# A change to a kernel

A Trainium2 kernel in Tile for eight cores. Each change is traced through the code before it is run; then its result is given, and at the end why.

## The inputs

From the reference program:

~~~python
kernel_name = 'mk_macaron_d1_jaxref_r8_1ec511'
~~~

The reference program's inputs, by name, type and shape, before any split over the cores:

~~~text
L0_attn_x: bfloat16 [2, 512, 512]
L0_attn_norm_w: bfloat16 [512]
L0_attn_in_proj_w: bfloat16 [18560, 512]
L0_attn_conv_w: bfloat16 [10240, 4]
L0_attn_conv_b: bfloat16 [10240]
L0_attn_dt_bias: bfloat16 [128]
L0_attn_A_log: bfloat16 [128]
L0_attn_Dp: bfloat16 [128]
L0_attn_gnorm_w: bfloat16 [8192]
L0_attn_out_proj_w: bfloat16 [512, 8192]
L0_ffn_A: bfloat16 [8, 16, 512]
L0_ffn_B: bfloat16 [8, 512, 16]
L0_ffn_Wr: bfloat16 [8, 512]
L0_ffn_br: bfloat16 [8]
~~~

## The kernel

This version passes the check below. Parts that the changes do not touch are left out, as marked.

~~~python
import ml_dtypes
import numpy as np
from concourse import bass, mybir
BF = mybir.dt.bfloat16
F16 = mybir.dt.float16
F32 = mybir.dt.float32
ACT = mybir.ActivationFunctionType
ALU = mybir.AluOpType
AX = mybir.AxisListType
GROUPS = [list(range(8))]
EPS = 1e-5
NEG = -30000.0
A_FLOOR = -75.0
NRAW = 6
NREP = 5
def input_shard_spec():
    m = ("core_a", "core_b", "hbm")
    return {
        "L0_attn_x": (None, m, None),
        "L0_attn_dt_bias": (m,),
        "L0_attn_A_log": (m,),
        "L0_attn_Dp": (m,),
        "L0_attn_gnorm_w": (m,),
        "L0_attn_out_proj_w": (None, m),
    }
def _tables():
    t = {}
    t["ident"] = np.eye(128).astype(ml_dtypes.bfloat16)
    t["idr"] = np.repeat(np.eye(32), 4, axis=0).astype(ml_dtypes.bfloat16)
    t["ident16"] = np.eye(128).astype(np.float16)
    k = np.arange(128)
    t["tri"] = (k[:, None] <= k[None, :]).astype(np.float32)
    t["mask"] = (k[None, :] >= k[:, None]).astype(ml_dtypes.bfloat16)
    mv = np.zeros((128, 16, 128), np.float16)
    for p in range(2):
        for h in range(16):
            mv[p * 16 + h, h, :] = 1
    half = np.arange(64)
    mv[64:, :, :] = np.where((k // 2)[None, :] < half[:, None], NEG, 0.0).astype(np.float16)[:, None, :]
    t["mv"] = mv.reshape(128, 2048)
    st = np.zeros((128, 128), np.float16)
    st[32:64] = 1
    st[64:] = ((k // 2)[None, :] == half[:, None]).astype(np.float16)
    t["st"] = st
    sel = np.zeros((128, 4, 64), np.float32)
    for e in range(4):
        sel[k, e, e * 16 + k % 16] = 1
    rsel = np.zeros((128, 128), np.float32)
    pick = np.zeros((128, 64), np.float32)
    for tok in range(64):
        row = tok // 16 * 32 + tok % 16
        rsel[64 + tok, row] = 1
        pick[row, tok] = 1
    t["pick"] = pick
    t["pad"] = np.concatenate([rsel, pick, -pick], axis=1).astype(ml_dtypes.bfloat16)
    t["sel"] = sel.reshape(128, 256).astype(ml_dtypes.bfloat16)
    return t
def kernel(tc, ins, outs):
# ... lines 59 to 62 left out
    out = outs[0]
    tabs = {n: nc.inline_tensor(v, name=f"tab_{n}") for n, v in _tables().items()}
    with (
        tc.sbuf_pool(name="const", bufs=1) as cp,
        tc.tile_pool(name="dram", bufs=1, space=bass.MemoryType.DRAM) as dp,
        tc.psum_pool(name="psum", bufs=2) as pp,
    ):
        def ps_mm():
            return pp.tile([128, 512], F32, tag="mm", name="mm")
        def ps_tp(dt=BF, shape=(128, 1024)):
            return pp.tile(list(shape), dt, tag="tp", name="tp")
        def ps_q():
            return pp.tile([128, 512], F32, tag="q", name="q", bufs=4)
        early = tc.sbuf_pool(name="early", bufs=1)
        ep = early.__enter__()
        x0 = cp.tile([128, 512], BF, name="x0")
        nc.sync.dma_start(out=x0[:], in_=x_in[:, :, :].rearrange("b t d -> (b t) d"))
        an = ep.tile([128, 512], BF, name="an")
        nc.sync.dma_start(out=an[:], in_=ins["L0_ffn_A"][:, :, :].rearrange("h r d -> (h r) d"))
        bnat = ep.tile([128, 4, 8, 16], BF, name="bnat")
        for q in range(4):
            nc.sync.dma_start(
                out=bnat[:, q],
                in_=ins["L0_ffn_B"][:, q * 128 : (q + 1) * 128, :].rearrange("h p r -> p h r"),
            )
        pid = nc.sync.partition_id()
        ident = cp.tile([128, 128], BF, name="ident")
        nc.scalar.dma_start(out=ident[:], in_=tabs["ident"][:, :])
        wrn = ep.tile([8, 512], BF, name="wrn")
        nc.scalar.dma_start(out=wrn[:], in_=ins["L0_ffn_Wr"][:, :])
        nc.scalar.preload_act_table_set("natural_log_exp_and_others")
        br_b = cp.tile([128, 8], BF, name="br_b")
        nc.gpsimd.dma_start(out=br_b[:], in_=ins["L0_ffn_br"][:].partition_broadcast(128))
        nwb = ep.tile([128, 512], BF, name="nwb")
        nc.gpsimd.dma_start(out=nwb[:], in_=ins["L0_attn_norm_w"][:].partition_broadcast(128))
        dtb = cp.tile([128, 16], F32, name="dtb")
        nc.gpsimd.dma_start(out=dtb[:], in_=ins["L0_attn_dt_bias"][:].partition_broadcast(128))
        alog = cp.tile([128, 16], F32, name="alog")
        nc.gpsimd.dma_start(out=alog[:], in_=ins["L0_attn_A_log"][:].partition_broadcast(128))
        wdn = ep.tile([16, 512], BF, name="wdn")
        nc.sync.dma_start(out=wdn[:], in_=w_in[bass.ds(pid * 16 + 18432, 16), :])
        wn = []
        wn78 = cp.tile([128, 4, 2, 512], BF, tag="big", name="wn78")
        def load_w(pr):
            t = wn78[:, pr - 7] if pr > 6 else ep.tile([128, 2, 512], BF, name=f"wn{pr}")
            wn.append(t)
            if pr == 0:
                nc.sync.dma_start(out=t[:, 0], in_=w_in[bass.ds(pid * 128 + 16384, 128), :])
                return nc.sync.dma_start(out=t[:, 1], in_=w_in[bass.ds(pid * 128 + 17408, 128), :])
            base = 8192 + (pr - 1) * 256 if pr < 5 else (pr - 5) * 256
            return nc.sync.dma_start(
                out=t if pr > 6 else t[:], in_=w_in[bass.ds(pid * 1024 + base, 256), :].rearrange("(j p) d -> p j d", p=128)
            )
        for pr in range(7):
            load_w(pr)
            if pr == 4:
                tri = cp.tile([128, 128], F32, name="tri")
                nc.sync.dma_start(out=tri[:], in_=tabs["tri"][:, :])
        eps = cp.tile([128, 1], F32, name="eps")
        nc.vector.memset(eps[:], EPS)
        eps2 = cp.tile([128, 1], F32, name="eps2")
        nc.vector.memset(eps2[:], EPS * EPS)
        one = cp.tile([128, 1], F32, name="one")
        nc.vector.memset(one[:], 1.0)
        onebf = cp.tile([128, 1], BF, name="onebf")
        nc.vector.memset(onebf[:], 1.0)
        ones = cp.tile([128, 128], F32, name="ones")
        nc.gpsimd.memset(ones[:], 1.0)
        onesb = cp.tile([128, 128], BF, name="onesb")
        nc.gpsimd.memset(onesb[:], 1.0)
        zeros = cp.tile([128, 128], BF, name="zeros")
        nc.gpsimd.memset(zeros[:], 0.0)
        E = mybir.EngineType
        sched = tc.manual_schedule(engines={E.PE, E.Activation, E.DVE, E.SP})
        sched.__enter__()
        def small(shape, name, dt=F32):
            return cp.tile(shape, dt, tag=f"sm_{name}", name=name, bufs=1)
        awt = cp.tile([128, 4, 136], BF, name="awt")
        bf8 = cp.tile([128, 512], BF, name="bf8")
# ... lines 142 to 193 left out
        wT = cp.tile([128, 4, 2320], BF, tag="wT", name="wT")
        def w_dt():
            tp = pp.tile([128, 1024], BF, tag="q", name="wtp", bufs=4)
            for k in range(4):
                nc.tensor.transpose(tp[:, k * 16 : (k + 1) * 16], wdn[:, k * 128 : (k + 1) * 128], ident[0:16, 0:16])
            nc.scalar.copy(wT[:, :, 2304:2320], tp[:, 0:64].rearrange("p (k c) -> p k c", k=4))
        def w_pair(pr, act, later=False):
            tp = pp.tile([128, 1024], BF, tag="q", name="wtp", bufs=4)
            tv = tp[:].rearrange("p (k c) -> p k c", k=4)
            for jj in range(2):
                for k in range(4):
                    nc.tensor.transpose(
                        tv[:, k, jj * 128 : (jj + 1) * 128], wn[pr][:, jj, k * 128 : (k + 1) * 128], ident[:]
                    )
            def evac():
                (nc.scalar.copy if act else nc.vector.tensor_copy)(wT[:, :, pr * 256 : (pr + 1) * 256], tv)
            return evac if later else evac()
        woT = cp.tile([128, 8, 512], BF, name="woT")
        def w_out_pair(kk):
            tp = pp.tile([128, 1024], BF, tag="q", name="wtp", bufs=4)
# ... lines 214 to 226 left out
        def ln_stats(parts, r, key=""):
            s6 = small([128, 2, 6], "s6" + key)[:, 0 : len(parts)]
            mv2 = small([128, 2], "mv2" + key)
            for i, part in enumerate(parts):
                nc.vector.bn_stats(s6[r, i], part)
            nc.vector.bn_aggr(mv2[r], s6[r])
            return mv2
        def rsqrt(src, r, name, **kw):
            ln = small([128, 1], "l" + name)
            rt = small([128, 1], name)
            nc.scalar.activation(ln[r], src, ACT.Ln, **kw)
            nc.scalar.activation(rt[r], ln[r], ACT.Exp, scale=-0.5)
            return rt
# ... lines 240 to 255 left out
        tp = pp.tile([128, 1024], BF, tag="mm", name="mm")
# ... lines 257 to 268 left out
        po = ps_mm()
        nc.tensor.matmul(po[:], ident[:], x0[:], start=True, stop=False)
        w_dt()
        tp = ps_tp()
        nc.tensor.transpose(tp[:, 0:128], low[:], ident[:])
        lt = small([128, 128], "lt", BF)
        nc.vector.tensor_copy(lt[:], tp[:, 0:128])
        nc.tensor.matmul(po[:], lt[:], bf8[:], start=False, stop=True)
        w0 = w_pair(0, True, later=True)
        mv2 = ln_stats([po[:]], full)
        h = ep.tile([128, 512], BF, name="h")
        s = rsqrt(mv2[:, 1:2], full, "s", scale=1.0 + EPS, bias=eps2[:])
        diag = ep.tile([128, 128], BF, name="diag")
        nc.scalar.activation(diag[:], ident[:], ACT.Copy, scale=s[:])
        for i in range(2):
            sl = slice(i * 256, (i + 1) * 256)
            nc.vector.scalar_tensor_tensor(
                out=h[:, sl], in0=po[:, sl], scalar=mv2[:, 0:1], in1=nwb[:, sl], op0=ALU.subtract, op1=ALU.mult
            )
        w1 = w_pair(1, True, later=True)
        hmine = cp.tile([128, 2, 4, 64], BF, name="hmine")
        for i in range(2):
            tp = ps_tp(F32, (128, 512))
            for k in range(2):
                kk = 2 * i + k
                nc.tensor.matmul(
                    tp[:, k * 128 : (k + 1) * 128], h[:, kk * 128 : (kk + 1) * 128], diag[:], start=True, stop=True
                )
            trigger = (nc.scalar.copy if i else nc.vector.tensor_copy)(
                hmine[:, :, 2 * i : 2 * i + 2, :].rearrange("p b k t -> p k b t"),
                tp[:, 0:256].rearrange("p (k b t) -> p k b t", k=2, b=2),
# ... lines 300 to 303 left out
        w_pair(3, False)
        rstd = rsqrt(mv2[:, 1:2], full, "rstd", bias=eps[:])
        rp = small([128, 1], "rp")
        nc.vector.tensor_scalar(out=rp[:], in0=rstd[:], scalar1=1.0, scalar2=None, op0=ALU.add)
        rm = small([128, 1], "rm")
        nc.vector.tensor_scalar(
            out=rm[:], in0=rstd[:], scalar1=mv2[:, 0:1], scalar2=-1.0, op0=ALU.mult, op1=ALU.mult
        )
        res = cp.tile([128, 512], F32, name="res")
        nc.vector.tensor_scalar(
            out=res[:], in0=po[:], scalar1=rp[:], scalar2=rm[:], op0=ALU.mult, op1=ALU.add
        )
        w_pair(4, True)
        w_pair(5, False)
        trigger = trigger.ins
        def after_gather(dma):
            tc.add_manual_dep(
                dma.ins,
                trigger.name,
                mybir.DependencyInfo(mybir.DependencyClass.Sync, mybir.DependencyReason.DATA),
                reason="the gather goes first on the DMA engines",
            )
        def gtab(shape, dt, name, src, rows=slice(0, 128), pool=None):
            t = (pool or cp).tile(shape, dt, name=name)
            after_gather(nc.sync.dma_start(out=t[rows], in_=src))
            return t
        sttab = gtab([128, 128], F16, "sttab", tabs["st"][:, :])
        mktab = gtab([128, 128], F16, "mktab", tabs["mv"][64:128, 0:128], slice(64, 128))
        mvboth = cp.tile([128, 2, 16, 128], F16, tag="mv", name="mvboth")
        mvs = [mvboth[:, i] for i in range(2)]
        for t in mvs:
            after_gather(nc.sync.dma_start(out=t[0:32], in_=tabs["mv"][0:32, :].rearrange("p (h i) -> p h i", h=16)))
        mvtab = gtab(
            [64, 16, 128], F16, "mvtab", tabs["mv"][0:32, :].rearrange("p (h i) -> p h i", h=16), slice(32, 64)
        )
        ident16 = gtab([128, 128], F16, "ident16", tabs["ident16"][:, :])
        st = cp.tile([128, 8, 128], F16, name="st")
        for pr in range(7, 9):
            after_gather(load_w(pr))
        hT = cp.tile([128, 2, 8, 4, 64], BF, tag="hT", name="hT")
        with tc.collective(replica_groups=GROUPS, shared_outs=[hT[:]], sems=8) as cc:
            for b in range(2):
                inc = cc.remote_dma_broadcast_einops(
                    hT[:, b], hmine[:, b], remote_sem=cc.sems[b], repeat="R p k t -> S p R k t"
                )
            for b in range(2):
                cc.wait_inc(cc.sems[b], inc, acquire=[hT[:, b]])
        res_hi = cp.tile([128, 512], BF, name="res_hi")
        nc.gpsimd.tensor_copy(res_hi[64:128], res[64:128])
        res_lo = cp.tile([128, 512], BF, name="res_lo")
        nc.gpsimd.tensor_tensor(out=res_lo[64:128], in0=res[64:128], in1=res_hi[64:128], op=ALU.subtract)
        nega = cp.tile([128, 16], F32, name="nega")
        nc.scalar.activation(nega[:], alog[:], ACT.Exp)
        raws = []
        for i in range(NRAW):
            t = cp.tile([128, 515], BF, name=f"raw{i}")
            nc.gpsimd.memset(t[:, 0:3], 0.0)
            raws.append(t)
        nc.gpsimd.tensor_copy(st[:], sttab[:].unsqueeze(1).to_broadcast([128, 8, 128]))
        for t in mvs:
            nc.gpsimd.tensor_copy(t[64:128], mktab[64:128].unsqueeze(1).to_broadcast([64, 16, 128]))
        def dt_chain():
            pd = ps_mm()
            for q in range(8):
                b, c = divmod(q, 4)
                for hh in range(2):
                    for k in range(4):
                        nc.tensor.matmul(
                            pd[hh * 64 : (hh + 1) * 64, q * 16 : (q + 1) * 16],
                            hT[:, b, 2 * c + hh, k, :],
                            wT[:, k, 2304:2320],
                            start=k == 0,
                            stop=k == 3,
                        )
            pdv = pd[:, 0:128].rearrange("p (q h) -> p q h", q=8)
            z = dtile("dz")
            nc.vector.tensor_tensor(out=z[:], in0=pdv, in1=dtb[:].unsqueeze(1).to_broadcast([128, 8, 16]), op=ALU.add)
            az = dtile("daz")
            nc.scalar.activation(az[:], z[:], ACT.Abs)
            nc.scalar.activation(az[:], az[:], ACT.Exp, scale=-1.0)
            nc.scalar.activation(az[:], az[:], ACT.Ln, bias=one[:])
            yield
            dtv = dtile("dtv")
            nc.vector.scalar_tensor_tensor(out=dtv[:], in0=z[:], scalar=0.0, in1=az[:], op0=ALU.max, op1=ALU.add)
            av = dtile("av")
            nc.vector.tensor_tensor(
                out=av[:], in0=dtv[:], in1=nega[:].unsqueeze(1).to_broadcast([128, 8, 16]), op=ALU.mult
            )
            nc.vector.tensor_scalar(out=av[:], in0=av[:], scalar1=-1.0, scalar2=A_FLOOR, op0=ALU.mult, op1=ALU.max)
            lndt = dtile("lndt")
            nc.vector.tensor_scalar(out=lndt[:], in0=dtv[:], scalar1=1e-18, scalar2=None, op0=ALU.max)
            nc.scalar.activation(lndt[:], lndt[:], ACT.Ln)
            yield
            pc = ps_tp(F32, (128, 512))
            avf = av[:].rearrange("p q h -> p (q h)")
            nc.tensor.matmul(pc[:, 0:128], tri[:], avf, start=True, stop=True)
            nc.tensor.matmul(pc[:, 128:256], ones[:], avf, start=True, stop=True)
            pcv = pc[:, 0:256].rearrange("p (s q h) -> p s q h", s=2, q=8)
            yield
            acs = dtile("acs")
            nc.vector.tensor_copy(acs[:], pcv[:, 0])
            jp = dtile("jp")
            nc.vector.tensor_tensor(out=jp[:], in0=lndt[:], in1=acs[:], op=ALU.subtract)
            pk = wp.tile([128, 8, 64], F16, name="pk")
            nc.vector.tensor_copy(pk[:, :, 0:16], jp[:])
            nc.vector.tensor_tensor(out=pk[:, :, 16:32], in0=jp[:], in1=pk[:, :, 0:16], op=ALU.subtract)
            nc.vector.tensor_copy(pk[:, :, 32:48], acs[:])
            nc.vector.tensor_tensor(out=pk[:, :, 48:64], in0=acs[:], in1=pk[:, :, 32:48], op=ALU.subtract)
            ei = dtile("ei", BF)
            nc.scalar.activation(ei[:], acs[:], ACT.Exp)
            nc.scalar.activation(dA[:], pcv[:, 1], ACT.Exp)
            nc.vector.tensor_tensor(out=dec[:], in0=jp[:], in1=pcv[:, 1], op=ALU.add)
            yield
            tpe = ps_tp()
            for q in range(8):
                nc.tensor.transpose(tpe[0:16, q * 128 : (q + 1) * 128], ei[:, q, :], ident[:])
            tpk = [pp.tile([128, 1024], F16, tag="q", name="tpk", bufs=4) for _ in range(2)]
            for q in range(8):
                nc.tensor.transpose(tpk[q // 4][0:64, (q % 4) * 128 : (q % 4 + 1) * 128], pk[:, q, :], ident16[:])
            for i in range(2):
                sl = slice(i * 4, i * 4 + 4)
                nc.scalar.copy(ipT[32:64, sl], tpk[i][32:64, 0:512].rearrange("p (q j) -> p q j", q=4))
                i, sl = 1 - i, slice(4 - i * 4, 8 - i * 4)
                nc.vector.tensor_copy(st[0:32, sl], tpk[i][0:32, 0:512].rearrange("p (q j) -> p q j", q=4))
            nc.scalar.activation(dec[:], dec[:], ACT.Exp)
            eT = wp.tile([128, 16, 128], BF, tag="E", name="eT", bufs=3)[0:16, 0:8]
            nc.scalar.copy(eT[:], tpe[0:16, :].rearrange("p (q j) -> p q j", q=8))
            nc.sync.dma_start(out=e_d[:, :, :].rearrange("q h i -> h q i"), in_=eT[:])
        def rhs_h(k, b):
            return hT[:, b, :, k, :]
        def in_proj(j, b, ps):
            for k in range(4):
                nc.tensor.matmul(
                    ps[:].rearrange("p (r t) -> p r t", r=8),
                    wT[:, k, j * 128 : (j + 1) * 128],
                    rhs_h(k, b),
                    start=k == 0,
                    stop=k == 3,
                )
            return ps
        raw_d = {}
        count = [0]
        def pre_conv(j, b, act=False):
            ps = in_proj(j, b, ps_mm())
            raw = raws[count[0] % NRAW]
            count[0] += 1
            (nc.scalar.copy if act else nc.vector.tensor_copy)(raw[:, 3:515], ps[:])
            d = dp.tile([32, 4, 515], BF, name=f"raw_d{j}_{b}")
            nc.sync.dma_start(out=d[:, :, :].rearrange("c g t -> g c t"), in_=raw[:])
            raw_d[j, b] = d
        reps = {}
        def load_rep(j, b):
            d = raw_d[j, b][:, :, :]
            t = wp.tile([128, 2060], BF, tag="rep", name="rep", bufs=NREP)
            nc.sync.dma_start(
                out=t[:, 0:2057], in_=bass.AP(d.tensor, d.offset, [[2060, 32], [1, 4], [1, 2057]])
            )
            reps[j, b] = t
        def conv(j, b, dst):
            ps = ps_mm()
            t = reps[j, b]
            for g in range(4):
                nc.tensor.matmul(
                    ps[g * 32 : (g + 1) * 32, :],
                    dg[:, j * 4 + g, :],
                    t[:, g * 515 : g * 515 + 512],
                    start=True,
                    stop=True,
                )
            nc.scalar.activation(dst, ps[:], ACT.Silu, bias=cb[:, j : j + 1])
        bcT = cp.tile([128, 2, 2, 512], BF, name="bcT")
        btok = cp.tile([128, 2, 3, 128], BF, name="btok")
        cbm = cp.tile([128, 2, 4, 128], BF, name="cbm")
        def bc_stage(b):
            tp = ps_tp()
            for c in range(3):
                nc.tensor.transpose(tp[:, c * 128 : (c + 1) * 128], bcT[:, b, 0, c * 128 : (c + 1) * 128], ident[:])
            nc.vector.tensor_copy(btok[:, b], tp[:, 0:384].rearrange("p (c n) -> p c n", c=3))
            ps = ps_tp(F32, (128, 512))
            for c in range(4):
                sl = slice(c * 128, (c + 1) * 128)
                nc.tensor.matmul(ps[:, sl], bcT[:, b, 0, sl], bcT[:, b, 1, sl], start=True, stop=True)
            nc.vector.tensor_tensor(
                out=cbm[:, b],
                in0=ps[:].rearrange("p (c i) -> p c i", c=4),
                in1=mask[:].unsqueeze(1).to_broadcast([128, 4, 128]),
                op=ALU.mult,
            )
        hidT = [cp.tile([128, 512], BF, name=f"hidT{j}") for j in range(8)]
        hid = [cp.tile([128, 4, 1024], BF, tag="hid0", name="hid0")]
        sg = [cp.tile([128, 8, 512], BF, tag="sg0", name="sg0")]
        def hid_tok(j, b):
            tp = ps_tp()
            for c in range(4):
                nc.tensor.transpose(tp[:, c * 128 : (c + 1) * 128], hidT[j][:, c * 128 : (c + 1) * 128], ident[:])
            nc.vector.tensor_copy(
                hid[b][:, :, j * 128 : (j + 1) * 128], tp[:, 0:512].rearrange("p (c n) -> p c n", c=4)
            )
        def gate(j, b):
            ps = in_proj(10 + j, b, ps_mm() if b else ps_q())
            nc.scalar.activation(
                sg[b][:, j].rearrange("p (t r i) -> p r t i", r=8, t=4),
                ps[:].rearrange("p (r t i) -> p r t i", r=8, t=4),
                ACT.Silu,
            )
        M = [[None] * 4, [None] * 4]
        Cs = [[None] * 4, [None] * 4]
        prev = [[[None, None] for _ in range(4)] for _ in range(2)]
        hs_of = {}
        def seg_rows(q):
            nc.vector.tensor_tensor(
                out=mvs[q % 2][32:64],
                in0=mvtab[32:64],
                in1=ipT[32:64, q].unsqueeze(1).to_broadcast([32, 16, 128]),
                op=ALU.mult,
            )
        def seg(q):
            b, c = divmod(q, 4)
            m = wp.tile([128, 16, 128], BF, tag="M", name="M", bufs=8)
            M[b][c] = m
            for n in range(4):
                ps = ps_q()
                nc.tensor.matmul(ps[:], st[:, q, :], mvs[q % 2][:, n * 4 : (n + 1) * 4, :], start=True, stop=True)
                nc.scalar.activation(m[:, n * 4 : (n + 1) * 4, :], ps[:].rearrange("p (h i) -> p h i", h=4), ACT.Exp)
        def mask_cb(b, c):
            m = M[b][c]
            nc.vector.tensor_tensor(
                out=m[:], in0=m[:], in1=cbm[:, b, c].unsqueeze(1).to_broadcast([128, 16, 128]), op=ALU.mult
            )
        def scaled_c_load(b, c):
            e = wp.tile([128, 16, 128], BF, tag="E", name="E", bufs=3)
            nc.sync.dma_start(out=e[:], in_=e_d[4 * b + c].partition_broadcast(128))
            Cs[b][c] = e
        def scaled_c(b, c, eng=None):
            e = Cs[b][c]
            (eng or nc.vector).tensor_tensor(
                out=e[:],
                in0=e[:],
                in1=bcT[:, b, 1, c * 128 : (c + 1) * 128].unsqueeze(1).to_broadcast([128, 16, 128]),
                op=ALU.mult,
            )
        def state_scale(b, c, n):
            hs = wp.tile([128, 8, 64], BF, tag="hs", name="hs", bufs=3)
            hs_of[b, c, n] = hs
            nc.gpsimd.tensor_tensor(
                out=hs[:],
                in0=hid[b][:, c, n * 512 : (n + 1) * 512].rearrange("p (h e) -> p h e", h=8),
                in1=dec[:, 4 * b + c, n * 8 : (n + 1) * 8].unsqueeze(2).to_broadcast([128, 8, 64]),
                op=ALU.mult,
            )
        def state(b, c, n):
            if c > 0:
                t = wp.tile([128, 8, 64], BF, tag="pvt", name="pvt", bufs=2)
                nc.gpsimd.tensor_tensor(
                    out=t[:],
                    in0=prev[b][c][n][:].rearrange("p (h e) -> p h e", h=8),
                    in1=dA[:, 4 * b + c, n * 8 : (n + 1) * 8].unsqueeze(2).to_broadcast([128, 8, 64]),
                    op=ALU.mult,
                )
            pv = wp.tile([128, 512], BF, tag=f"prev{n}", name="prev", bufs=3)
            ps = ps_q()
            nc.tensor.matmul(
                ps[:], btok[:, b, c], hs_of[b, c, n][:].rearrange("p h e -> p (h e)"), start=True, stop=True
            )
            if c == 0:
                nc.vector.tensor_copy(pv[:], ps[:])
            else:
                nc.vector.tensor_tensor(
                    out=pv[:], in0=ps[:], in1=t[:].rearrange("p h e -> p (h e)"), op=ALU.add
                )
            prev[b][c + 1][n] = pv
        sq = {}
        def ymix(b, j):
            y = ps_q()
            for c in range(4):
                for kind in range(2 if c else 1):
                    for hh in range(2):
                        hd = 2 * j + hh
                        o = y[hh * 64 : (hh + 1) * 64, c * 128 : (c + 1) * 128]
                        cols = slice(hd * 64, (hd + 1) * 64)
                        if kind:
                            lhs = prev[b][c][j // 4][:, (hd % 8) * 64 : (hd % 8 + 1) * 64]
                        else:
                            lhs = hid[b][:, c, cols]
                        rhs = (M[b][c], Cs[b][c])[kind]
                        nc.tensor.matmul(o, lhs, rhs[:, hd, :], start=kind == 0, stop=kind == (1 if c else 0))
            yd = wp.tile([128, 512], BF, tag="yd", name="yd", bufs=2)
            nc.vector.scalar_tensor_tensor(
# ... lines 592 to 599 left out
        def square(b, j):
            t = wp.tile([128, 512], BF, tag="sq", name="sq", bufs=3)
            nc.scalar.activation(t[:], sg[b][:, j], ACT.Square)
            sq[b, j] = t
        def sumsq(b, j, pq):
            if j == 0:
                nc.tensor.matmul(pq[:, 0:4], zeros[:], zeros[:, 0:4], start=True, stop=False)
            for tt in range(4):
                nc.tensor.matmul(
                    pq[:, tt : tt + 1],
                    sq[b, j][:, tt * 128 : (tt + 1) * 128],
                    onesb[:, 0:1],
                    start=False,
                    stop=j == 7 and tt == 3,
                )
        def tok(t, j, tt):
            return t[:, j, tt * 128 : (tt + 1) * 128]
        def rms(pq):
            lr = small([128, 4], "lr")
            rr = small([128, 4], "rr")
            nc.scalar.activation(lr[:], pq[:, 0:4], ACT.Ln, scale=1.0 / 1024, bias=eps[:])
            nc.scalar.activation(rr[:], lr[:], ACT.Exp, scale=-0.5)
            return rr
        def exchange(rb, send, stream):
            with tc.collective(replica_groups=GROUPS, shared_outs=[rb], sems=1, stream=stream) as cc:
                (rs,) = cc.sems
                inc = cc.remote_dma_broadcast_einops(
                    rb, send, remote_sem=rs, rearrange="R (S i) t f -> S (R i) t f"
                )
                cc.wait_inc(rs, inc, acquire=[rb])
        def final_last(x2, ps_out):
# ... lines 631 to 633 left out
            h0 = slice(0, 256)
            def residual(dst, rows, sl):
                for i, part in enumerate((res_hi, res_lo)):
                    for hf in range(2):
                        nc.tensor.matmul(
                            dst[hf][rows, h0], sl, part[64:128, cols[hf]], start=i == 0, stop=False
                        )
            def ranks(dst, hf):
                for e in range(4):
                    nc.tensor.matmul(
                        dst[hf][r, h0], sel[:, e, :], rall[:, 1, e, cols[hf]], start=False, stop=False
                    )
# ... lines 646 to 673 left out
            pv = ps_mm()
            nc.tensor.matmul(pv[r, 0:1], pick[:], mv2[:, 1:2], start=True, stop=True)
            rstd = rsqrt(pv[r, 0:1], r, "rstdf", bias=eps[r])
            pl = ps_tp(F32, (128, 512))
            for k in range(4):
                nc.tensor.matmul(pl[r, 0:136], zt[:, k], awt[:, k, :], start=k == 0, stop=k == 3)
            low = ffn_low(pl, rstd, 0, 64, "f")
            ranks(xo, 1)
            tp = ps_tp()
            nc.tensor.transpose(tp[:, 0:64], low[r], ident[r, r])
            lt = small([128, 64], "ltf", BF)
            nc.vector.tensor_copy(lt[:], tp[:, 0:64])
            for hf in range(2):
                nc.tensor.matmul(xo[hf][r, h0], lt[:], bf8[:, cols[hf]], start=False, stop=True)
            fs = small([64, 2, 256], "fsf", BF)
            nc.vector.tensor_copy(fs[:, 0], xo[0][r, h0])
            nc.scalar.copy(fs[:, 1], xo[1][r, h0])
            fp = cp.tile([64, 2, 8, 256], BF, tag="hid0", name="fp")
            with tc.collective(replica_groups=GROUPS, shared_outs=[fp[:]], sems=2, stream="f1") as cc:
# ... lines 693 to 698 left out
            for hf in range(2):
                nc.sync.dma_start(out=out[1, :, cols[hf]].rearrange("(r p) f -> p r f", p=64), in_=fp[:, hf])
        x2 = res
        fsend = cp.tile([128, 512], BF, name="fsend")
        def final(b):
            r = slice(b * 64, (b + 1) * 64)
            ps = ps_tp(F32, (128, 512))
            for g in range(2):
                for e in range(2):
                    o = b * 64 + g * 32
                    nc.tensor.matmul(
                        ps[o : o + 32, :], sel[:, e, 0:32], rall[:, b, 2 * g + e, :], start=e == 0, stop=e == 1
                    )
            nc.vector.tensor_tensor(out=x2[r], in0=ps[r, :], in1=res[r], op=ALU.add)
            got = []
            yield from ffn(x2, b * 64, 64, got)
            nc.vector.tensor_tensor(out=fsend[r], in0=got[0][r, :], in1=x2[r], op=ALU.add)
            with tc.collective(replica_groups=GROUPS, shared_outs=[fin[r]], sems=1, stream="f0") as cc:
                (rs,) = cc.sems
                inc = cc.remote_dma_broadcast_einops(fin[r], fsend[r], remote_sem=rs, repeat="R p f -> S p R f")
                cc.wait_inc(rs, inc, acquire=[fin[r]])
            nc.sync.dma_start(out=out[b].rearrange("(r p) f -> p r f", p=64), in_=fin[r])
        pre_conv(0, 0)
        pre_conv(1, 0)
        w_pair(6, True)
        early.__exit__(None, None, None)
        late = tc.sbuf_pool(name="late", bufs=1, reuse_waits="tile")
        wp = late.__enter__()
        def dtile(name, dt=F32):
            return wp.tile([128, 8, 16], dt, name=name)
        dA = cp.tile([128, 8, 16], F32, name="dA")
        dec = cp.tile([128, 8, 16], F32, name="dec")
        e_d = dp.tile([8, 16, 128], BF, name="e_d")
        ipT = wp.tile([64, 8, 128], F16, name="ipT")
        dtc = dt_chain()
        next(dtc)
        cwr = cp.tile([128, 40], BF, name="cwr")
        cbb = cp.tile([128, 10], BF, name="cbb")
        for off, mul, j, n in ((8192, 128, 0, 1), (9216, 128, 1, 1), (0, 1024, 2, 8)):
            rows = bass.ds(pid * mul + off, n * 128)
            nc.sync.dma_start(
                    out=cwr[:, j * 4 : (j + n) * 4],
                    in_=ins["L0_attn_conv_w"][rows, :].rearrange("(a c) i -> (c i) a", c=32),
                )
            nc.sync.dma_start(
                    out=cbb[:, j : j + n], in_=ins["L0_attn_conv_b"][rows].rearrange("(j p) -> p j", p=128)
                )
        idr = cp.tile([128, 32], BF, name="idr")
        nc.sync.dma_start(out=idr[:], in_=tabs["idr"][:, :])
        mask = cp.tile([128, 128], BF, name="mask")
        nc.sync.dma_start(out=mask[:], in_=tabs["mask"][:, :])
        gnb = cp.tile([128, 8], BF, name="gnb")
        nc.sync.dma_start(out=gnb[:], in_=ins["L0_attn_gnorm_w"][:].rearrange("(k p) -> p k", p=128))
        dcb = cp.tile([128, 8], BF, name="dcb")
        for hh in range(2):
            nc.sync.dma_start(
                    out=dcb[hh * 64 : (hh + 1) * 64, :],
                    in_=ins["L0_attn_Dp"][:].rearrange("(j t) -> t j", t=2)[hh].partition_broadcast(64),
                )
        pad = cp.tile([128, 256], BF, name="pad")
        nc.sync.dma_start(out=pad[:], in_=tabs["pad"][:, :])
        pick = cp.tile([128, 64], F32, name="pick")
        nc.sync.dma_start(out=pick[:], in_=tabs["pick"][:, :])
        sel = cp.tile([128, 4, 64], BF, name="sel")
        nc.sync.dma_start(out=sel[:], in_=tabs["sel"][:, :].rearrange("p (e m) -> p e m", e=4))
        dg = cp.tile([128, 40, 32], BF, name="dg")
        nc.gpsimd.tensor_tensor(
            out=dg[:],
            in0=idr[:].unsqueeze(1).to_broadcast([128, 40, 32]),
            in1=cwr[:].unsqueeze(2).to_broadcast([128, 40, 32]),
            op=ALU.mult,
        )
        cb = cp.tile([128, 10], F32, name="cb")
        nc.gpsimd.tensor_copy(cb[:], cbb[:])
        gn = cp.tile([128, 8], F32, name="gn")
        nc.gpsimd.tensor_copy(gn[:], gnb[:])
        dcol = cp.tile([128, 8], F32, name="dcol")
        nc.gpsimd.tensor_copy(dcol[:], dcb[:])
        pre_conv(0, 1)
        next(dtc)
        pre_conv(1, 1)
        w7 = w_pair(7, True, later=True)
        w8 = w_pair(8, True, later=True)
        w7()
        next(dtc)
        next(dtc)
        w8()
        load_rep(0, 0)
        pre_conv(2, 0)
        pre_conv(3, 0, act=True)
        next(dtc, None)
        load_rep(1, 0)
        seg_rows(0)
        pre_conv(4, 0)
        seg_rows(1)
        pre_conv(5, 0, act=True)
        won = cp.tile([128, 4, 1024], BF, tag="big", name="won")
        nc.sync.dma_start(out=won[:], in_=w_out[:, :].rearrange("(q p) k -> p q k", p=128))
        load_rep(0, 1)
        load_rep(1, 1)
        for q in range(8):
            if 0 < q < 7:
                seg_rows(q + 1)
            seg(q)
            pre_conv(*((6 + q, 0) if q < 4 else (q - 2, 1)))
            if q == 2:
                for c in range(1, 4):
                    scaled_c_load(0, c)
        load_rep(2, 0)
        load_rep(3, 0)
        nc.scalar.preload_act_table_set("silu_and_others")
        gate(0, 0)
        gate(1, 0)
        conv(0, 0, bcT[:, 0, 0])
        conv(1, 0, bcT[:, 0, 1])
        load_rep(4, 0)
        load_rep(5, 0)
        gate(2, 0)
        bc_stage(0)
        conv(0, 1, bcT[:, 1, 0])
        conv(1, 1, bcT[:, 1, 1])
        load_rep(6, 0)
        load_rep(7, 0)
        gate(3, 0)
        bc_stage(1)
        for j in range(8):
            conv(2 + j, 0, hidT[j][:])
            if j < 6:
                load_rep(*((8 + j, 0) if j < 2 else (j, 1)))
            if j < 4:
                gate(4 + j, 0)
            else:
                pre_conv(j + 2, 1, act=True)
            if j:
                hid_tok(j - 1, 0)
            if j < 4:
                w_out_pair(2 * j)
            if j == 4:
                state_scale(0, 0, 0)
                state_scale(0, 1, 0)
            if j >= 5:
                state(0, j - 5, 0)
            if j == 6:
                state_scale(0, 2, 0)
            if j % 2 == 0:
                mask_cb(0, j // 2)
            elif j < 6:
                scaled_c(0, (j + 1) // 2)
        hid_tok(7, 0)
        state_scale(0, 0, 1)
        state_scale(0, 1, 1)
        hid.append(cp.tile([128, 4, 1024], BF, tag="big", name="hid1"))
        sg.append(cp.tile([128, 8, 512], BF, tag="mv", name="sg1"))
        pq = ps_q()
        for j in range(9):
            if 1 <= j <= 3:
                state(0, j - 1, 1)
                if j == 2:
                    state_scale(0, 2, 1)
            if j < 8:
                ymix(0, j)
                gate(j, 1)
                conv(2 + j, 1, hidT[j][:])
                if j < 4:
                    load_rep(6 + j, 1)
# ... lines 864 to 883 left out
        rall = cp.tile([128, 2, 4, 512], BF, tag="wT", name="rall")
        fin = cp.tile([128, 8, 512], BF, tag="hT", name="fin")
        send = wp.tile([128, 2060], BF, tag="rep", name="send", bufs=NREP)
        sendv = send[:, 0:2048].rearrange("p (t f) -> p t f", t=4)
        for tt in range(4):
            ps = ps_mm()
            for j in range(8):
                nc.tensor.matmul(ps[:], tok(sg[0], j, tt), woT[:, j, :], start=j == 0, stop=j == 7)
            if tt == 0:
                sumsq(0, 7, pq)
                rr = rms(pq)
            nc.scalar.activation(sendv[:, tt], ps[:], ACT.Copy, scale=rr[:, tt : tt + 1])
            if tt == 0:
                scaled_c(1, 1)
                scaled_c(1, 2)
            else:
                state(1, tt - 1, 1)
                if tt == 2:
# ... lines 902 to 908 left out
        fin0 = final(0)
        acc = [ps_mm(), ps_mm(), ps_q()]
        pq = ps_q()
        def out_step(j):
            for tt in range(3):
                nc.tensor.matmul(acc[tt][:], tok(sg[1], j, tt), woT[:, j, :], start=j == 0, stop=j == 7)
            sumsq(1, j, pq)
# ... lines 916 to 929 left out
        for _ in fin0:
# ... lines 931 to 942 left out
        send = wp.tile([128, 2060], BF, tag="rep", name="send", bufs=NREP)
# ... lines 944 to 946 left out
        for i, (src, dst, tt) in enumerate(parts):
# ... lines 948 to 958 left out
        for _ in final_last([ps_mm(), ps_mm()], ps_q):
# ... lines 960 to 963 left out
~~~

## The check

Each version is built for the chip and then run in the instruction-level simulator with its race detector on. The run must end, and the outputs must be finite and agree with the reference within bounds. A version can fail by a data race, a semaphore race, a deadlock, NaN or inf, wrong values, a read of memory that it has not written, or a refusal by the build. The simulator fills memory that was never written with NaN and refuses most reads of bytes that still belong to an earlier tile. Tile gives a tile its slot at its first write; tiles of one tag take their slots in the order in which the code first writes them, while other ready work may be reordered; a deadlock over slots is found when the kernel is built.

## Change 1, to the kernel above

~~~diff
--- before.py
+++ after.py
@@ -9,7 +9,7 @@
 AX = mybir.AxisListType
 GROUPS = [list(range(8))]
 EPS = 1e-5
-NEG = -30000.0
+BIG = 1e30
 A_FLOOR = -75.0
 NRAW = 6
 NREP = 5
@@ -31,17 +31,9 @@
     k = np.arange(128)
     t["tri"] = (k[:, None] <= k[None, :]).astype(np.float32)
     t["mask"] = (k[None, :] >= k[:, None]).astype(ml_dtypes.bfloat16)
-    mv = np.zeros((128, 16, 128), np.float16)
-    for p in range(2):
-        for h in range(16):
-            mv[p * 16 + h, h, :] = 1
-    half = np.arange(64)
-    mv[64:, :, :] = np.where((k // 2)[None, :] < half[:, None], NEG, 0.0).astype(np.float16)[:, None, :]
-    t["mv"] = mv.reshape(128, 2048)
-    st = np.zeros((128, 128), np.float16)
-    st[32:64] = 1
-    st[64:] = ((k // 2)[None, :] == half[:, None]).astype(np.float16)
-    t["st"] = st
+    r = k % 32
+    t["ind"] = ((r[:, None] % 4 == np.arange(4)) & (r[:, None] < 16)).astype(np.float16)
+    t["ji"] = np.stack([r < 8, (r >= 8) & (r < 16)], axis=1).astype(np.float32)
     sel = np.zeros((128, 4, 64), np.float32)
     for e in range(4):
         sel[k, e, e * 16 + k % 16] = 1
@@ -327,15 +319,8 @@
             t = (pool or cp).tile(shape, dt, name=name)
             after_gather(nc.sync.dma_start(out=t[rows], in_=src))
             return t
-        sttab = gtab([128, 128], F16, "sttab", tabs["st"][:, :])
-        mktab = gtab([128, 128], F16, "mktab", tabs["mv"][64:128, 0:128], slice(64, 128))
-        mvboth = cp.tile([128, 2, 16, 128], F16, tag="mv", name="mvboth")
-        mvs = [mvboth[:, i] for i in range(2)]
-        for t in mvs:
-            after_gather(nc.sync.dma_start(out=t[0:32], in_=tabs["mv"][0:32, :].rearrange("p (h i) -> p h i", h=16)))
-        mvtab = gtab(
-            [64, 16, 128], F16, "mvtab", tabs["mv"][0:32, :].rearrange("p (h i) -> p h i", h=16), slice(32, 64)
-        )
+        ind = gtab([128, 4], F16, "ind", tabs["ind"][:, :])
+        ji = gtab([128, 2], F32, "ji", tabs["ji"][:, :])
         ident16 = gtab([128, 128], F16, "ident16", tabs["ident16"][:, :])
         st = cp.tile([128, 8, 128], F16, name="st")
         for pr in range(7, 9):
@@ -359,9 +344,8 @@
             t = cp.tile([128, 515], BF, name=f"raw{i}")
             nc.gpsimd.memset(t[:, 0:3], 0.0)
             raws.append(t)
-        nc.gpsimd.tensor_copy(st[:], sttab[:].unsqueeze(1).to_broadcast([128, 8, 128]))
-        for t in mvs:
-            nc.gpsimd.tensor_copy(t[64:128], mktab[64:128].unsqueeze(1).to_broadcast([64, 16, 128]))
+        pk = cp.tile([128, 8, 128], F16, name="pk")
+        nc.gpsimd.memset(pk[:], 0.0)
         def dt_chain():
             pd = ps_mm()
             for q in range(8):
@@ -404,11 +388,13 @@
             nc.vector.tensor_copy(acs[:], pcv[:, 0])
             jp = dtile("jp")
             nc.vector.tensor_tensor(out=jp[:], in0=lndt[:], in1=acs[:], op=ALU.subtract)
-            pk = wp.tile([128, 8, 64], F16, name="pk")
-            nc.vector.tensor_copy(pk[:, :, 0:16], jp[:])
-            nc.vector.tensor_tensor(out=pk[:, :, 16:32], in0=jp[:], in1=pk[:, :, 0:16], op=ALU.subtract)
-            nc.vector.tensor_copy(pk[:, :, 32:48], acs[:])
-            nc.vector.tensor_tensor(out=pk[:, :, 48:64], in0=acs[:], in1=pk[:, :, 32:48], op=ALU.subtract)
+            pkv = pk[:].rearrange("p q (n r) -> p q n r", n=4)
+            jpv = jp[:].rearrange("p q (n h) -> p q n h", n=4)
+            acv = acs[:].rearrange("p q (n h) -> p q n h", n=4)
+            nc.vector.tensor_copy(pkv[:, :, :, 0:4], jpv)
+            nc.vector.tensor_tensor(out=pkv[:, :, :, 4:8], in0=jpv, in1=pkv[:, :, :, 0:4], op=ALU.subtract)
+            nc.vector.tensor_copy(pkv[:, :, :, 8:12], acv)
+            nc.vector.tensor_tensor(out=pkv[:, :, :, 12:16], in0=acv, in1=pkv[:, :, :, 8:12], op=ALU.subtract)
             ei = dtile("ei", BF)
             nc.scalar.activation(ei[:], acs[:], ACT.Exp)
             nc.scalar.activation(dA[:], pcv[:, 1], ACT.Exp)
@@ -419,12 +405,19 @@
                 nc.tensor.transpose(tpe[0:16, q * 128 : (q + 1) * 128], ei[:, q, :], ident[:])
             tpk = [pp.tile([128, 1024], F16, tag="q", name="tpk", bufs=4) for _ in range(2)]
             for q in range(8):
-                nc.tensor.transpose(tpk[q // 4][0:64, (q % 4) * 128 : (q % 4 + 1) * 128], pk[:, q, :], ident16[:])
+                nc.tensor.transpose(tpk[q // 4][:, (q % 4) * 128 : (q % 4 + 1) * 128], pk[:, q, :], ident16[:])
             for i in range(2):
-                sl = slice(i * 4, i * 4 + 4)
-                nc.scalar.copy(ipT[32:64, sl], tpk[i][32:64, 0:512].rearrange("p (q j) -> p q j", q=4))
-                i, sl = 1 - i, slice(4 - i * 4, 8 - i * 4)
-                nc.vector.tensor_copy(st[0:32, sl], tpk[i][0:32, 0:512].rearrange("p (q j) -> p q j", q=4))
+                for eng, a in (("v", i), ("s", 1 - i)):
+                    sl = slice(a * 4, a * 4 + 4)
+                    src = tpk[a][:, 0:512].rearrange("p (q j) -> p q j", q=4)
+                    if eng == "v":
+                        nc.vector.tensor_scalar(
+                            out=mvT[:, sl], in0=src, scalar1=ji[:, 1:2], scalar2=ji[:, 0:1], op0=ALU.mult, op1=ALU.add
+                        )
+                    else:
+                        nc.scalar.activation(st[:, sl], src, ACT.Identity, scale=ji[:, 0:1], bias=ji[:, 1:2])
+                if i == 0:
+                    seg_rows(0)
             nc.scalar.activation(dec[:], dec[:], ACT.Exp)
             eT = wp.tile([128, 16, 128], BF, tag="E", name="eT", bufs=3)[0:16, 0:8]
             nc.scalar.copy(eT[:], tpe[0:16, :].rearrange("p (q j) -> p q j", q=8))
@@ -510,21 +503,26 @@
         Cs = [[None] * 4, [None] * 4]
         prev = [[[None, None] for _ in range(4)] for _ in range(2)]
         hs_of = {}
+        mvs = {}
         def seg_rows(q):
+            mvs[q] = wp.tile([128, 4, 128], F16, tag="mv", name="mv", bufs=3)
             nc.vector.tensor_tensor(
-                out=mvs[q % 2][32:64],
-                in0=mvtab[32:64],
-                in1=ipT[32:64, q].unsqueeze(1).to_broadcast([32, 16, 128]),
+                out=mvs[q][:],
+                in0=mvT[:, q].unsqueeze(1).to_broadcast([128, 4, 128]),
+                in1=ind[:].unsqueeze(2).to_broadcast([128, 4, 128]),
                 op=ALU.mult,
             )
         def seg(q):
             b, c = divmod(q, 4)
             m = wp.tile([128, 16, 128], BF, tag="M", name="M", bufs=8)
             M[b][c] = m
-            for n in range(4):
-                ps = ps_q()
-                nc.tensor.matmul(ps[:], st[:, q, :], mvs[q % 2][:, n * 4 : (n + 1) * 4, :], start=True, stop=True)
+            banks = [ps_q() if (4 * q + n) % 6 < 4 else ps_tp(F32, (128, 512)) for n in range(4)]
+            for n, ps in enumerate(banks):
+                r = slice(32 * n, 32 * n + 32)
+                nc.tensor.matmul(ps[:], st[r, q, :], mvs[q][r], start=True, stop=True)
+            for n, ps in enumerate(banks):
                 nc.scalar.activation(m[:, n * 4 : (n + 1) * 4, :], ps[:].rearrange("p (h i) -> p h i", h=4), ACT.Exp)
+            nc.gpsimd.tensor_scalar(out=m[:], in0=m[:], scalar1=BIG, scalar2=None, op0=ALU.min)
         def mask_cb(b, c):
             m = M[b][c]
             nc.vector.tensor_tensor(
@@ -729,7 +727,7 @@
         dA = cp.tile([128, 8, 16], F32, name="dA")
         dec = cp.tile([128, 8, 16], F32, name="dec")
         e_d = dp.tile([8, 16, 128], BF, name="e_d")
-        ipT = wp.tile([64, 8, 128], F16, name="ipT")
+        mvT = wp.tile([128, 8, 128], F16, name="mvT")
         dtc = dt_chain()
         next(dtc)
         cwr = cp.tile([128, 40], BF, name="cwr")
@@ -788,22 +786,24 @@
         pre_conv(3, 0, act=True)
         next(dtc, None)
         load_rep(1, 0)
-        seg_rows(0)
+        seg_rows(1)
         pre_conv(4, 0)
-        seg_rows(1)
-        pre_conv(5, 0, act=True)
         won = cp.tile([128, 4, 1024], BF, tag="big", name="won")
         nc.sync.dma_start(out=won[:], in_=w_out[:, :].rearrange("(q p) k -> p q k", p=128))
         load_rep(0, 1)
         load_rep(1, 1)
+        convs = [(j, 0) for j in range(5, 10)] + [(j, 1) for j in range(2, 10)]
         for q in range(8):
-            if 0 < q < 7:
-                seg_rows(q + 1)
+            if q < 6:
+                seg_rows(q + 2)
             seg(q)
-            pre_conv(*((6 + q, 0) if q < 4 else (q - 2, 1)))
+            for _ in range(2 if q % 2 else 1):
+                pre_conv(*convs.pop(0))
             if q == 2:
                 for c in range(1, 4):
                     scaled_c_load(0, c)
+        for jb in convs:
+            pre_conv(*jb)
         load_rep(2, 0)
         load_rep(3, 0)
         nc.scalar.preload_act_table_set("silu_and_others")
@@ -827,8 +827,6 @@
                 load_rep(*((8 + j, 0) if j < 2 else (j, 1)))
             if j < 4:
                 gate(4 + j, 0)
-            else:
-                pre_conv(j + 2, 1, act=True)
             if j:
                 hid_tok(j - 1, 0)
             if j < 4:
@@ -848,7 +846,7 @@
         state_scale(0, 0, 1)
         state_scale(0, 1, 1)
         hid.append(cp.tile([128, 4, 1024], BF, tag="big", name="hid1"))
-        sg.append(cp.tile([128, 8, 512], BF, tag="mv", name="sg1"))
+        sg.append(cp.tile([128, 8, 512], BF, name="sg1"))
         pq = ps_q()
         for j in range(9):
             if 1 <= j <= 3:
~~~

### Trace

1. Hunks in order.
   - `NEG` gives way to `BIG = 1e30`. The tables `mv` and `st` give way to `ind` [128,4] F16 and `ji` [128,2] F32.
   - `sttab`, `mktab`, `mvboth` and `mvtab` go, with the gpsimd fills of `st` and `mvs`. `pk` becomes a `cp` tile [128,8,128], zeroed by gpsimd.
   - `dt_chain` writes `pk` in four groups of 32 columns. It transposes all 128 rows, writes `mvT` (DVE) and `st` (ACT), and calls `seg_rows(0)`.
   - `seg_rows` allocates tag "mv", bufs=3. `seg` uses four K=32 matmuls over tags "q" and "tp", then a gpsimd min.
   - `ipT` becomes `mvT`. The pre_conv order changes. `sg1` loses tag "mv".

2. Algebra. `pkv` places head 4n+h' at column 32n+h' (jp high), +4 (jp low), +8 (acs high) and +12 (acs low). Columns 16 to 31 stay 0 from the memset. After the transpose these are partitions.
   - `st` = x·ji0 + ji1 gives jp on r<8, 1 on 8..15 and 0 above.
   - `mvT` = x·ji1 + ji0 gives 1 on r<8, acs on 8..15 and 0 above.
   - `ind` keeps r%4==h' and r<16.
   - The contraction over 32 rows is jp_high[j] + jp_low[j] + acs_high[i] + acs_low[i] for head 4n+h'.
   - For n=0, h'=0 the rows are 0, 4, 8 and 12; for n=3, h'=3 they are 99, 103, 107 and 111. This equals the old exponent without the -30000 term.

3. Are all bytes of `pk` written before the transposes? `nc.gpsimd.memset(pk[:], 0.0)` writes the whole tile and the four DVE writes follow under tracked dependencies. `pk` is no longer assigned inside `dt_chain`, so the closure finds the outer tile. Each transpose writes [128,128] fp16; four fill columns 0:512 of each `tpk`, exactly what `src` reads. fp16 in and fp16 out suits a transpose.

4. Operand legality. The strides of `pkv` are 128, 32 and 1 with counts 8, 4 and 4; 4·32 equals 128, so q and n even fold. `tensor_scalar` takes one PSUM input and F32 [P,1] scalars of one dtype. ACT.Identity takes scale and bias as per-partition pointers, and the Trainium skill puts identity in every table set as filler. The min on gpsimd touches only `m`, in SBUF. Nothing is refused here.

5. Names. `mvs = {}` and `seg_rows` are defined before `next(dtc)` runs, and `mvT` is created before `dtc`. In the last part of the chain, i=0 makes DVE write `mvT[:,0:4]` and ACT write `st[:,4:8]`; then `seg_rows(0)` reads `mvT[:,0]`. i=1 writes the other halves. All eight q are covered in both tiles, before the later `seg_rows(1)` and `seg(0)`.

6. Slots of "mv". q=0 and q=1 are written before the loop. At trip 0 `seg_rows(2)` takes the third slot. At trip 1 `seg_rows(3)` needs the slot of q=0, whose matmuls were issued by `seg(0)`. At trip 5 `seg_rows(7)` needs that of q=4, used by `seg(4)`. No later instruction is required for a release, so there is no cycle.

7. PSUM slots. (4q+n)%6 gives, for q=0, four "q"; for q=1, tp, tp, q, q; for q=2, q, q, tp, tp; q=3 repeats q=0. At most four "q" and two "tp" are held at once, matching bufs 4 and 2. The matmuls of one `seg` all come before its Exps, but no fifth bank of a tag is needed. Older holders (`tpk`, `tpe`) are drained by copies issued before. "mm" keeps two banks, so the tags total eight.

8. Could row tiles collide in a bank? `st[r, q, :]` and `mvs[q][r]` both start at 32n, so four row tiles may run together. The skill's PSUM page warns that different row tiles must not write one bank at once. Here `banks` holds four distinct tiles. A reused bank waits for the Exp that read it, and hence for the earlier matmul. This closes.

9. pre_conv count. `convs` has 5+8 = 13 entries. The loop pops 1,2,1,2,1,2,1,2 = 12, and `for jb in convs` runs (9,1). (5,0) replaces the removed call, and j=6..9 for b=1 replace the removed `else`. Each `raw_d` is filled before its `load_rep`. The six raw tiles rotate with tracked reads.

10. Space. Gone are `mvtab` 4096, two tables 512 and the old `pk` 1024. New are `pk` 2048, "mv" 3072 and small tables. `mvboth` 8192 is exchanged for an untagged `sg1` 8192. The sum is slightly down: `cp` falls by about 2.5 KiB and `wp` rises by 2 KiB.

11. What does the lost -30000 do? For i<j the exponent is acs_i − acs_j + lndt_j. With a floor of −75 per token it may be as large as 127·75 = 9525, so Exp can overflow and the bf16 `m` can hold inf. The old table left only i//2 == j//2 unmasked, at most about 75, which is finite. Does inf reach a product with mask zero? `nc.gpsimd.tensor_scalar(out=m[:], in0=m[:], scalar1=BIG, ..., op0=ALU.min)` stands before `mask_cb` on the same tile, so min(inf, 1e30) = 1e30 and 1e30·0 = 0. NaN cannot form: the inputs to the sum are finite fp16 (9600 < 65504). True entries with i≥j have exponents of at most about lndt and are untouched by the clamp.

12. Is the min ordered with its neighbours? It depends on the four ACT writes and `mask_cb` depends on it, all through tile `m`. In place with one shape, each core reads and writes its own partitions. What remains open is whether an inf held briefly in `m` is itself reported by the simulator. How large the drawn decays are is not printed either.

13. The left-out lines (ymix, ffn, final_last) are not decided on. Slots, banks, counts and algebra close. The riskiest new access is the unclamped Exp output, closed for values by the min against `BIG`. If anything fails, it is that transient inf. The forecast is a pass, with E the main rival.

Verdict before the run: it passes the check (chance of passing: 60 in 100).

### Result

The version produced NaN or inf.

~~~text
concourse.bass_interp.WorkerFailure: Worker process crashed during simulation: 1 (exit code 1), 2 (exit code 1), 3 (exit code 1), 4 (exit code 1), 5 (exit code 1), 6 (exit code 1), 7 (exit code 1), 8 (exit code 1)
Worker 1 raised bass_rust.NonfiniteError: dt.float32@q_641_set:[[512, 128], [1, 512]]_acted has 32004 nonfinite elements, 48.834228515625%
(The other workers' errors are in this exception's `raised`, and on stderr.)
~~~

## Trying a fix

Steps 11 to 13 found it. `q_641_set` is a bank from `ps_q()`, `_acted` its Exp result in `seg`: 32004 = 4·(126·127/2), four heads' pairs with i ≤ j−2. The GpSimd min comes after Exp; the ceiling must precede it. An exponent ceiling in PSUM suffices without mask rows.

~~~diff
--- before.py
+++ after.py
@@ -10,5 +10,5 @@
 GROUPS = [list(range(8))]
 EPS = 1e-5
-BIG = 1e30
+BIG = 80.0
 A_FLOOR = -75.0
 NRAW = 6
@@ -522,6 +522,6 @@
                 nc.tensor.matmul(ps[:], st[r, q, :], mvs[q][r], start=True, stop=True)
             for n, ps in enumerate(banks):
+                nc.vector.tensor_scalar(out=ps[:], in0=ps[:], scalar1=BIG, scalar2=None, op0=ALU.min)
                 nc.scalar.activation(m[:, n * 4 : (n + 1) * 4, :], ps[:].rearrange("p (h i) -> p h i", h=4), ACT.Exp)
-            nc.gpsimd.tensor_scalar(out=m[:], in0=m[:], scalar1=BIG, scalar2=None, op0=ALU.min)
         def mask_cb(b, c):
             m = M[b][c]
~~~

Exp of at most 80 is about 5.5e34, finite in fp32 and bf16, and `mask_cb` multiplies it by zero where i<j. Entries with i≥j stay below the ceiling. VectorE may rewrite fp32 PSUM in place, and Tile orders matmul, min and Exp per bank. No slot or byte is added. The remaining risk is a second fault behind the first stop, in the row tiles or left-out lines. Chance of passing: 85 in 100.

The patched version passed the check.

The pass confirms that a ceiling of 80 on the exponent, set in PSUM before Exp, removes the overflow; the version was not run on a chip. It cures the fault and keeps the four K=32 matmuls and the dropped mask rows. It gives up the min on GpSimd: each bank's Exp now waits for VectorE as well. The run does not show how far below 80 the kept exponents lie.

## Why change 1 failed

The rule is that each activation result must itself be finite; the message brings it, since it names the activated fp32 value. fp32 exp overflows near 88.7. Before the change, `NEG` with `k // 2` blocks left only the adjacent future token unmasked, which `A_FLOOR = -75.0` keeps near 75. On a chip only the checker's objection falls away: per the code, the GpSimd min of change 1 turns inf into 1e30 before `mask_cb` (not run).

The trace in hindsight. Step 11 stopped too early. Its arithmetic holds, but it found the overflow and then took it as closed: "min(inf, 1e30) = 1e30 and 1e30·0 = 0. NaN cannot form". This assumed that only a value reaching `mask_cb` counts, while the check names "NaN or inf" as a failure of its own, apart from wrong values. Step 12 left open whether a brief inf in `m` is reported, and step 13 still ranked a pass first. The objection comes before `m`, at the fp32 Exp result.

Step 11 also had the bound of 75 for adjacent tokens. Two tokens can give 150, past the limit of fp32 exp, so nearly half of each bank could overflow if the decays reach the floor. Their size is not printed, but the removed `NEG` and the new `BIG` pointed to an expected overflow. The patched version sets its ceiling before the Exp, where step 11's bound was needed.

The bank, slot and pre_conv counts in steps 6, 7 and 9 hold on recount.

To carry over. When a mask added before an Exp is replaced by a clamp after it, bound the Exp's argument at the unmasked positions: under this checker an inf in the activation result fails even if the next instruction removes it.
